# A change to a kernel

A Trainium2 kernel in raw Bass. Each change is traced through the code before it is run; then its result is given, and at the end why.

## The inputs

The reference program's inputs, by name, type and shape:

~~~text
L0_attn_x: float32 [4, 512, 256]
L0_attn_Wq: float32 [256, 256]
L0_attn_Wk: float32 [256, 256]
L0_attn_Wv: float32 [256, 256]
L0_attn_Wo: float32 [256, 256]
L0_ffn_gate_w: float32 [16, 256]
L0_ffn_expert_gate_up: float32 [16, 352, 256]
L0_ffn_expert_down: float32 [16, 256, 176]
L0_ffn_shared_gate_up: float32 [1408, 256]
L0_ffn_shared_down: float32 [256, 704]
L0_ffn_shared_gate_vec: float32 [1, 256]
~~~

## The kernel

This version passes the check below. Parts that the changes do not touch are left out, as marked.

~~~python
import math
from contextlib import ExitStack
import concourse.bass as bass
from concourse import mybir
P = 128
B, S, D = 4, 512, 256
H, DH = 16, 16
TB = S // P
NT = B * TB
KT = D // P
E, K, I, SI = 16, 4, 176, 704
EPS = 1e-5
SLOTS = 6
SR = SLOTS * DH
MR = 3
QR = SR + MR
OCT = 8
# ... lines 18 to 21 left out
FHALF = SI % P
LCOLS = KT * 2 * I + D
SCOLS = LCOLS + D
WCOLS = SCOLS + LCOLS
PAGES = (B * S * K - E) // P + E
TWO_ONES = 1.0 + 0x3F80 / 2 ** 23
ORDER_S = [0, B - 1, 1, 2]
XROW = D + E + 1
# ... lines 30 to 36 left out
COUNTED = ("cst", "cst16", "before", "pages", "fresh", "place", "ends", "delta", "idx")
# ... lines 38 to 52 left out
BF16 = mybir.dt.bfloat16
SLOTS_OF = {0: (0, 0, 0, 1, 2, 1), 1: (1, 2, 0, 0, 0, 1)}
MAXU = [(0, 0, 8, 4), (1, 0, 4, 2), (1, 4, 4, 2)] + [(i, h, 2, 1) for i in (2, 3) for h in range(0, OCT, 2)]
# ... lines 56 to 62 stand in the diff
def second_half(item):
    return item[0] in ("score", "pv", "copy", "norm") and item[1] >= QUAD // 2 or item == ("turn1", 1)
def users_of(item):
    return A_USERS.get(item[0]) or M_USERS.get(item[0]) or P_USERS.get(item[0], "")
def apart(eng):
    eng.nop(nofuse=True)
ORDER = [
# ... lines 70 to 80 left out
    ("pv", 0, 1), ("mput", 2), ("score", 1, 0), ("score", 1, 1), ("v", 0), ("add",), ("pv", 0, 2), ("score", 1, 2),
    ("high", 2), ("copy", 0), ("max", 1, 7), ("split", 2), ("high", 3), ("pv", 0, 3), ("score", 1, 3), ("max", 1, 8),
    ("v", 1), ("mid", 2), ("mput", 3), ("pv", 1, 0), ("score", 1, 4), ("xn2",), ("max", 1, 9), ("max", 1, 10),
# ... lines 84 to 109 stand in the diff
    ("score", 2, 3), ("max", 0, 4), ("max", 0, 5), ("max", 0, 6), ("pv", 2, 0), ("max", 0, 7), ("score", 2, 4),
    ("max", 0, 8), ("pv", 2, 1), ("score", 2, 5), ("max", 0, 9), ("max", 0, 10), ("score", 3, 0), ("score", 3, 1),
    ("msplit", 0), ("pv", 2, 2), ("pv", 2, 3), ("score", 3, 2), ("copy", 2), ("score", 3, 3), ("max", 1, 0),
# ... lines 113 to 131 left out
        self.items, self.start, self.past = items, start, past
        n = {k: 0 for k in ("a", "aA", "aD", "p", "pA", "pD")}
        self.index, self.upto, self.order = {}, {}, {"a": [], "p": []}
        for item in items:
# ... lines 136 to 153 left out
A_RING, P_RING = 3, 1
def segments():
    start, out = FREE, []
    past = None
    for items in [P_ORDER, AP_ORDER] + [ORDER] * (B - 2) + [AM_ORDER, T_ORDER]:
        seg = past = Segment(items, start, past)
# ... lines 160 to 166 stand in the diff
        def sem(name):
            return ctx.enter_context(nc.semaphore(name))
        a_ps = ctx.enter_context(nc.psum_tensor("a_ps", [P, A_RING, 2, 512], F32))
# ... lines 170 to 174 left out
        xrow = t["xrow"]
        wo_hi, wo_lo, gw_hi, gw_lo = t["wo_hi"], t["wo_lo"], t["gw_hi"], t["gw_lo"]
        causal = sb("causal", [P, P], BF16)
        rope = sb("rope", [P, 2, S])
        wqkv_hi = sb("wqkv_hi", [P, KT, 3 * D], F32R)
        wqkv_lo = sb("wqkv_lo", [P, KT, 3 * D], F32R)
        assert t["choice_base"] + t["choice_bytes"] <= nc.sbuf_base
        probs = sb("probs", [P, 4, 1024])
        QT = sb("QT", [P, 2, H, S], BF16)
        KTt = sb("KTt", [P, 2, H, S], BF16)
# ... lines 185 to 187 left out
        xn = sb("xn", [P, 2, D])
        xT_hi = sb("xT_hi", [P, KT, S], F32R)
        xT_lo = sb("xT_lo", [P, KT, S], F32R)
        rot = sb("rot", [P, 2, S])
        assert nc.sbuf_base <= t["chosen_base"]
        rest = sb("rest", [P, 2, S])
        parts = sb("parts", [P, 2, 3, S], BF16)
# ... lines 195 to 199 left out
        att = sb("att", [P, S])
        rsum = sb("rsum", [P, 2, TB, QUAD])
        attn = sb("attn", [P, TB, P])
        stats = sb("stats", [P, NT, 6])
        mv = sb("mv", [P, NT, 2])
        rs = sb("rs", [P, NT])
        neg = sb("neg", [P, NT])
        shift = sb("shift", [P, NT])
# ... lines 208 to 211 left out
        mrs = sb("mrs", [P, TB])
        mshift = sb("mshift", [P, TB])
# ... lines 214 to 231 stand in the diff
        var_ready = sem("var_ready")
        root_step = sem("root_step")
        root_ready = sem("root_ready")
# ... lines 235 to 241 left out
        zeros_set = sem("zeros_set")
        ids_in_sem = sem("ids_in_sem")
        mix_ready = sem("mix_ready")
        xn_ready = sem("xn_ready")
        a_ready = sem("a_ready")
        a_act = sem("a_act")
        a_dve = sem("a_dve")
# ... lines 249 to 251 left out
        roped = sem("roped")
        high_ready = sem("high_ready")
        rest_ready = sem("rest_ready")
        mid_ready = sem("mid_ready")
        low_ready = sem("low_ready")
        put_in = [sem(f"put_in{i}") for i in range(2)]
# ... lines 258 to 267 left out
        ws_qkv = staged[:, 0:KT * 3 * D].rearrange("p (k n) -> p k n", k=KT)
        ws_wo = staged[:, KT * 3 * D:KT * 4 * D].rearrange("p (k n) -> p k n", k=KT)
        ws_gw = staged[:, KT * 4 * D:KT * (4 * D + P)].rearrange("p (k n) -> p k n", k=KT)
# ... lines 271 to 277 left out
        def wait_act(eng, seg, item):
            eng.wait_ge(act_used[ring_of(seg, item)], seg.used("A", item))
        def wait_dve(eng, seg, item):
            eng.wait_ge(dve_used[ring_of(seg, item)], seg.used("D", item))
        def unit(seg, item):
            ring, n = seg.index[item]
            return (seg.start[ring] + n) % (A_RING if ring == "a" else P_RING)
        def wait_unit(eng, seg, item):
# ... lines 286 to 291 stand in the diff
                    eng.dma_start(to[s + SLOTS * (c % 2):SR:2 * SLOTS, p % 2], parts[:, c % 2, part]).then_inc(put_in[c % 2], 16)
        def run(eng, emit):
            for n, seg in enumerate(segments()):
# ... lines 295 to 300 stand in the diff
            return ap.rearrange("p (h d) -> p h d", d=DH)
# ... lines 302 to 314 stand in the diff
                rows = slice(j * ZPAGES * P, min(PAGES, (j + 1) * ZPAGES) * P)
                half = t["acc"][1 + j // 4]
                tiles = slice(j % 4 * ZACC * P, min(NT + 1, (j % 4 + 1) * ZACC) * P)
                for to, n in ((t["xs"][rows, :], XROW), (half[tiles, :], D)):
                    count = to.shape[0] // P
                    sp.dma_start(to.rearrange("(n p) d -> p n d", p=P),
                                 zeros[:, 0:n].unsqueeze(1).to_broadcast([P, count, n])).then_inc(t["xs_zeroed"], 16)
            def emit(seg, item, a, p, m):
                kind = item[0]
                if kind == "mturn":
                    g = item[1]
                    sp.wait_ge(a_act, seg.at("aA", item))
                    for part in range(MR):
                        sp.dma_start(QT[SR + part:SR + part + 1, a % 2, g * OCT:(g + 1) * OCT, :],
                                     nT[part * OCT:(part + 1) * OCT, :]).then_inc(nrows_in[g], 16)
                    if a == 0 and g == 0:
                        sp.wait_ge(zeros_set, 3)
                        sp.dma_start(t["acc"][0][NT * P:, :], zeros[:, 0:D]).then_inc(t["xs_zeroed"], 16)
                    zero(2 * a + g)
                elif kind == "hput":
                    c = item[1]
                    sp.wait_ge(high_ready, p * 4 + c + 1)
                    if p >= 2:
                        sp.wait_ge(a_ready, seg.at("a", ("score", QUAD - 1, len(SCU) - 1)))
                    lay(sp, c, p, 0)
                elif kind == "mput":
                    c = item[1]
                    sp.wait_ge(mid_ready, p * 4 + c + 1)
                    lay(sp, c, p, 1)
                    sp.wait_ge(low_ready, p * 4 + c + 1)
                    lay(sp, c, p, 2)
                elif kind == "consts":
                    sp.wait_ge(v_moved, B)
                    for j in range(1, SH):
                        sp.dma_start(t["raw_w"][:, j - 1], wsh_in[j]).then_inc(t["raw_in"][j], 16)
                    sp.wait_ge(a_dve, seg.past.at("aD", ("lturn",)))
                    sp.dma_start(t["cst"][:], cst_in).then_inc(t["cst_in"], 16)
                    sp.dma_start(t["cst16"][:], cst16_in).then_inc(t["cst_in"], 16)
# ... lines 353 to 355 left out
        def _(pool):
            def scales(n):
                c = slice(n * TB, (n + 1) * TB)
                pool.wait_ge(var_ready, n + 1)
                pool.tensor_scalar(rs[:, c], mv[:, c, 1], EPS, None, ALU.add).then_inc(scale_step, 1)
                pool.tensor_scalar(neg[:, c], mv[:, c, 0], -1.0, None, ALU.mult).then_inc(scale_step, 1)
                pool.wait_ge(scale_step, 2 * n + 1)
                pool.tensor_tensor(rs[:, c], rs[:, c], power[:, 0:TB], ALU.pow).then_inc(root_step, 1)
                pool.wait_ge(root_step, n + 1)
                pool.wait_ge(scale_step, 2 * n + 2)
                pool.tensor_tensor(shift[:, c], neg[:, c], rs[:, c], ALU.mult).then_inc(root_ready, 1)
# ... lines 367 to 369 left out
            pool.memset(zeros[:], 0.0).then_inc(zeros_set, 1)
# ... lines 371 to 378 left out
            pool.memset(V[:, :, :, DH:2 * DH], 1.0).then_inc(ones_set, 1)
            pool.wait_ge(ones_set, 1)
# ... lines 381 to 404 stand in the diff
                    pool.tensor_scalar(mrs[:], mmv[:, :, 1], EPS, None, ALU.add).then_inc(mscale_step, 1)
                    pool.tensor_scalar(mneg[:], mmv[:, :, 0], -1.0, None, ALU.mult).then_inc(mscale_step, 1)
                    pool.wait_ge(mscale_step, 2 * n - 1)
                    pool.tensor_tensor(mrs[:], mrs[:], power[:, 0:TB], ALU.pow).then_inc(mroot_step, 1)
                    pool.wait_ge(mroot_step, n)
                    pool.wait_ge(mscale_step, 2 * n)
                    pool.tensor_tensor(mshift[:], mneg[:], mrs[:], ALU.mult).then_inc(mroot_ready, 1)
                elif kind == "score":
                    q, u = item[1:]
                    j, h0, nh = SCU[u]
                    pool.wait_ge(a_act, seg.at("aA", item))
                    w = S - j * P
                    pr = probs[:, (q * len(SCU) + u) % 4, 0:nh * w].rearrange("p (h n) -> p h n", h=nh)[:, :, 0:P]
                    pool.affine_select(out=pr, in_=pr, pattern=[[0, nh], [1, P]], compare_op=ALU.is_ge,
                                       fill=0.0, base=0, channel_multiplier=-1).then_inc(masked, 1)
                elif kind == "zero":
                    pool.memset(t["count"][:], 0.0).then_inc(t["count_zeroed"], 1)
            run(pool, emit)
# ... lines 423 to 430 stand in the diff
                if kind == "xn" and p:
                    s = item[1]
                    if s == 0:
                        act.wait_ge(root_ready, p + 1)
# ... lines 435 to 446 stand in the diff
                        ins = nc.scalar.activation(mix[:, s, :], mix[:, s, :], ACT.Identity, bias=mshift[:, s:s + 1],
                                                   scale=mrs[:, s:s + 1])
                    ins.then_inc(mix_scaled, 1)
                elif kind == "xn2":
                    act.wait_ge(mroot_ready, m * 2 + 2)
                    for s in range(TB):
                        row = m * TB + s
                        ins = nc.scalar.activation(xrow[:, row, 0:D], x_all[:, row, :], ACT.Identity,
                                                   bias=mshift[:, s:s + 1], scale=mrs[:, s:s + 1])
                    ins.then_inc(mix_ready, 1)
                elif kind == "turn":
                    wait_unit(act, seg, item)
                    cols = slice(item[1] * P, (item[1] + 1) * P)
# ... lines 460 to 466 left out
                                   ).then_inc(act_used[ring_of(seg, item)], 1)
                elif kind == "high":
# ... lines 469 to 485 stand in the diff
                elif kind == "mturn":
                    wait_unit(act, seg, item)
# ... lines 488 to 491 left out
                    nc.scalar.copy(nT[:], a16[0:MR * OCT, unit(seg, item), 0:S]).then_inc(a_act, 1)
                elif kind == "score":
# ... lines 494 to 506 left out
                    nc.scalar.activation(dst, src, ACT.Exp, scale=float(DH) ** -0.5).then_inc(a_act, 1)
                elif kind == "copy":
                    n = item[1]
                    act.wait_ge(pv_done, (a * QUAD + n + 1) * TB)
                    if n % 2 == 0 and a * QUAD + n:
                        wait_unit(act, seg.past if n else seg, ("norm", (n - 1) % QUAD))
                    elif n % 2:
                        wait_unit(act, seg, ("norm", n - 1))
                    nc.scalar.copy(att[:], att_ps[:]).then_inc(att_copied, 1)
                elif kind == "turn1":
                    wait_unit(act, seg, item)
                    nc.scalar.copy(attT_hi[:, item[1], :], a_ps[:, unit(seg, item), 0, :]).then_inc(a_act, 1)
# ... lines 519 to 522 left out
                elif kind == "turn2":
                    wait_unit(act, seg, item)
                    nc.scalar.copy(x2T_hi[:], a_ps[:, unit(seg, item)]).then_inc(a_act, 1)
                elif kind == "logit":
                    wait_unit(act, seg, item)
                    nc.scalar.copy(logT[:], a_ps[:, unit(seg, item), 0, :]).then_inc(a_act, 1)
# ... lines 529 to 531 left out
        @block.vector
        def _(dve):
            x_all = t["x"]
            dve.nop(nofuse=True).then_inc(a_dve, 1)
            def statistics(n):
                tiles = range(n * TB, (n + 1) * TB)
                dve.wait_ge(x_in_sem[n], 16)
                for i in tiles:
                    ins = nc.vector.bn_stats(stats[:, i, :], x_all[:, i, :])
                ins.then_inc(stat_step, 1)
                dve.wait_ge(stat_step, n + 1)
                for i in tiles:
# ... lines 544 to 552 stand in the diff
                    ins = nc.vector.bn_stats(mstats[:, s, :], rows[:, s, :])
                ins.then_inc(mstep, 1)
                dve.wait_ge(mstep, before + 1)
# ... lines 556 to 558 left out
            def emit(seg, item, a, p, m):
                kind = item[0]
                if kind == "xn":
                    s = item[1]
# ... lines 563 to 576 stand in the diff
                    cols = slice(s * P, (s + 1) * P)
                    nc.vector.tensor_tensor(xT_lo[:, :, cols], place(seg, item)[:, 0:KT * P].rearrange(
                        "p (k n) -> p k n", k=KT), xT_hi[:, :, cols].bitcast(F32), ALU.subtract
                                            ).then_inc(dve_used[ring_of(seg, item)], 1)
                elif kind == "blk":
# ... lines 582 to 584 left out
                    if c % 2 == 0 and n:
                        dve.wait_ge(low_ready, n)
                    ps = place(seg, item)
                    nc.vector.tensor_tensor(rot[:, c % 2], ps, rope[:, 0], ALU.mult)
                    nc.vector.tensor_tensor(rest[:, 1 - c % 2], ps, rope[:, 1], ALU.mult
                                            ).then_inc(dve_used[ring_of(seg, item)], 1)
                elif kind == "split":
# ... lines 592 to 605 stand in the diff
                    i, h0, nh, hb = MAXU[u]
                    src = a_ps[:, unit(seg, item), :, 0:hb * (i + 1) * P].rearrange("p b (h n) -> p b h n", h=hb)
                    h = g * OCT + h0
                    nc.vector.tensor_reduce(nmax[:, i, h:h + nh].rearrange("p (b h) -> p b h", h=hb), src,
                                            AX.X, ALU.max, negate=True).then_inc(a_dve, 1)
                elif kind == "msplit":
# ... lines 612 to 614 left out
                    dve.wait_ge(a_dve, seg.at("aD", ("max", g, len(MAXU) - 1)))
                    nc.vector.tensor_copy(nparts[:, :, g, 0, :], nmax[:, :, o]).then_inc(nparts_step, 1)
                    dve.wait_ge(nparts_step, base + 1)
                    nc.vector.tensor_tensor(nrest[:, :, o], nmax[:, :, o], nparts[:, :, g, 0, :],
                                            ALU.subtract).then_inc(nparts_step, 1)
# ... lines 620 to 622 left out
                    nc.vector.tensor_tensor(nparts[:, :, g, 2, :], nrest[:, :, o], nparts[:, :, g, 1, :],
                                            ALU.subtract).then_inc(nparts_ready, 1)
                elif kind == "norm":
                    n = item[1]
                    wait_unit(dve, seg, item)
                    if n % 2 == 0 and a * QUAD + n:
                        wait_unit(dve, seg.past if n else seg, ("turn1", 0 if n else 1))
# ... lines 630 to 670 left out
        def _(pe):
            pe.wait_ge(pool_const, 6)
            def take(seg, item):
                ring, n = seg.index[item]
                size = A_RING if ring == "a" else P_RING
                used = {"A": a_act if ring == "a" else p_act, "D": a_dve if ring == "a" else p_dve}
                first, n = (seg, n - size) if n >= size else (seg.past, n - size)
                if first and first.order[ring]:
                    old = first.order[ring][n]
                    for who in users_of(old):
                        pe.wait_ge(used[who], first.at(ring + who, old))
                return unit(seg, item)
            def emit(seg, item, a, p, m):
                kind = item[0]
                if kind == "turn":
                    s = item[1]
                    pe.wait_ge(xn_ready, p * TB + s + 1)
# ... lines 688 to 702 stand in the diff
                    for k in range(KT):
                        ins = products(nc, to, (wqkv_hi[:, k, cols], wqkv_lo[:, k, cols]),
                                       (xT_hi[:, k, :], xT_lo[:, k, :]), k == 0, k == KT - 1)
                    ins.then_inc(ready[ring_of(seg, item)], 1)
                elif kind == "v":
                    s = item[1]
# ... lines 709 to 715 stand in the diff
                    for k in range(KT):
                        ins = products(nc, to[:, 0:D], (xT_hi[:, k, rows], xT_lo[:, k, rows]),
                                       (wqkv_hi[:, k, 2 * D:3 * D], wqkv_lo[:, k, 2 * D:3 * D]), k == 0, k == KT - 1)
# ... lines 719 to 730 stand in the diff
                    for n in range(nh):
                        h = g * OCT + h0 + n
# ... lines 733 to 740 left out
                    ins.then_inc(a_ready, 1)
                elif kind == "mturn":
# ... lines 743 to 748 left out
                    ins.then_inc(a_ready, 1)
                elif kind == "score":
# ... lines 751 to 756 stand in the diff
                    for n in range(nh):
                        h = q * QUAD + h0 + n
# ... lines 759 to 761 left out
                    ins.then_inc(a_ready, 1)
# ... lines 763 to 794 left out
                elif kind == "wo":
                    pe.wait_ge(a_dve, seg.at("aD", ("turn1", 1)))
                    r = take(seg, item)
                    for s in range(TB):
                        cols = slice(s * P, (s + 1) * P)
# ... lines 800 to 831 left out
def products(nc, out, left, right, first, last):
    for i, (l, r) in enumerate(((0, 0), (0, 1), (1, 0))):
        ins = nc.tensor.matmul(out, left[l], right[r], start=first and i == 0, stop=last and i == 2)
    return ins
# ... lines 836 to 847 left out
def route(nc, dve, t, link, part):
    logit, xrow = t["logit"], t["xrow"]
# ... lines 850 to 868 left out
        ins = nc.vector.max(top[:, i, :], prob[:, i, :])
# ... lines 870 to 889 left out
def combination(nc, t, link, part):
    xrow = t["xrow"]
# ... lines 892 to 901 left out
def ranks(nc, pe, t, to, part):
    o = PARTS[part]
    n = o.stop - o.start
    cst16, mask16 = t["cst16"], t["mask16"]
# ... lines 906 to 910 left out
        ins = nc.tensor.matmul(to[:, (i + 1) * E:(n + 1) * E].rearrange("p (n e) -> p n e", e=E),
                               cst16[:, 1, :],
                               mask16[:, o.start + i, :].unsqueeze(1).to_broadcast([P, n - i, E]),
                               start=False, stop=i == n - 1, skip_group_check=True)
    ins.then_inc(t["rank_ready"], 1)
def filled(nc, dve, t, link, part, counts):
    cst, cmp, pages = t["cst"], t["cmp"], t["pages"]
# ... lines 918 to 923 left out
    cmp, before = t["cmp"], t["before"]
# ... lines 925 to 931 left out
        ins = nc.vector.max(top[:, i, :], key[:, i, :])
    link(ins)
    nc.vector.tensor_scalar(idx[:, o, :], top[:, o, 0:K], -1.0, None, ALU.add).then_inc(t["idx_ready"], 1)
def first_slots(nc, dve, t, link, rank0):
    cst, cmp, before, pages, rank = (t[k] for k in ("cst", "cmp", "before", "pages", "rank"))
# ... lines 937 to 957 left out
    where = delta[:, 0, :].unsqueeze(1).to_broadcast([P, n, E])
# ... lines 959 to 962 left out
def ffn_block(nc, t, wsh_in, wex_in, out):
    with ExitStack() as ctx:
        def sb(name, shape, dt=F32):
            return ctx.enter_context(nc.sbuf_tensor(name, shape, dt))
        def sem(name):
            return ctx.enter_context(nc.semaphore(name))
        def pb(name, shape):
            return ctx.enter_context(nc.psum_tensor(name, shape, F32))
# ... lines 971 to 975 left out
        x_all, xrow, ident, ident16, logit = t["x"], t["xrow"], t["ident"], t["ident16"], t["logit"]
        rank_read, idx_ready = t["rank_read"], t["idx_ready"]
        xs, acc = t["xs"], t["acc"]
        ctx.enter_context(nc.sbuf_tensor("choice", [P, t["choice_bytes"]], mybir.dt.uint8))
# ... lines 980 to 991 left out
        ctx.enter_context(nc.sbuf_tensor("w_rest", [P, w_top - nc.sbuf_base], mybir.dt.uint8))
# ... lines 993 to 1004 left out
        xT_hi = nc.alloc_sbuf_tensor_at("rxT_hi", [P, 2, KT, P], F32R, offset=at)
        xT_lo = nc.alloc_sbuf_tensor_at("rxT_lo", [P, 2, KT, P], F32R, offset=at + 2 * D * 4)
        assert at + 4 * D * 4 <= t["row_base"] + NT * XROW * 4
        late = sb("late", [P, 3, TB, E])
        assert nc.sbuf_base == t["chosen_base"]
        ctx.enter_context(nc.sbuf_tensor("chosen", [P, t["chosen_bytes"]], mybir.dt.uint8))
# ... lines 1011 to 1020 left out
        ctx.enter_context(nc.sbuf_tensor("counted", [P, t["counted_bytes"]], mybir.dt.uint8))
        cst, before, pages, fresh, place, ends, delta, idx = (t[k] for k in COUNTED if k != "cst16")
# ... lines 1023 to 1034 left out
        mv = sb("ymv", [P, NT, 2])
        rs = sb("yrs", [P, NT])
        shift = sb("yshift", [P, NT])
# ... lines 1038 to 1620 left out
        def _(pe):
# ... lines 1622 to 1630 left out
            for s in range(TB):
                cols = slice(s * P, (s + 1) * P)
# ... lines 1633 to 1636 left out
            def gate_up(n):
# ... lines 1638 to 1642 left out
                for half, ps in ((0, gate_ps), (1, up_ps))[0:1 if j == SH - 1 else 2]:
                    for c in range(KT):
                        cols = slice((half * KT + c) * P, (half * KT + c + 1) * P)
# ... lines 1646 to 1657 left out
            for n in range(NSTEP):
# ... lines 1659 to 1697 left out
                for s in range(TB):
                    cols = slice(s * P, (s + 1) * P)
# ... lines 1700 to 1711 left out
            for p in range(PAGES + 2):
# ... lines 1713 to 1737 left out
                if 0 <= q < PAGES:
# ... lines 1739 to 1741 left out
                    else:
                        pe.wait_ge(y_copied, B)
                    to = y_ps[:, q % 2 * 2, :]
# ... lines 1745 to 1760 left out
            for a in (1, 2, 0):
                pe.wait_ge(total_in[a], 16)
                for i in range(PARTS[1].start, PARTS[1].stop):
# ... lines 1764 to 1770 stand in the diff
        t = {"x": sb("x_all", [P, NT, D]), "ident": sb("ident", [P, P]), "ident16": sb("ident16", [P, P], BF16),
             "logit": sb("logit", [P, NT, GC]), "row_base": nc.sbuf_base, "xrow": sb("xrow", [P, NT, XROW]),
             "raw0": sb("raw0", [P, GU + D]), "w_base": nc.sbuf_base}
        for name, cols in (("attT", S), ("wo", D), ("gw", P)):
# ... lines 1775 to 1800 left out
            t[base + "_bytes"] = at - t[base + "_base"]
        t["links"] = 0
# ... lines 1803 to 1809 stand in the diff
    import numpy as np
    import concourse.bacc as bacc
# ... lines 1812 to 1814 left out
    x = tiles_of_rows(np.asarray(L0_attn_x).reshape(B * S, D), NT)
    def by_pairs(w):
# ... lines 1817 to 1822 stand in the diff
    gw[:, E:GC] = np.asarray(L0_ffn_shared_gate_vec).T
    gw = tiles_of_rows(gw, KT)
# ... lines 1825 to 1831 stand in the diff
    wsh = []
    for part in range(2):
# ... lines 1834 to 1837 left out
    wsh = np.ascontiguousarray(np.concatenate(wsh, axis=2))
    gate_up = np.asarray(L0_ffn_expert_gate_up).transpose(0, 2, 1)
    down = np.asarray(L0_ffn_expert_down).transpose(0, 2, 1)
    wex = np.zeros((E, P, SCOLS), np.float32)
# ... lines 1842 to 1846 left out
    ids = np.arange((NT + 1) * P, dtype=np.int32).reshape(NT + 1, P).T
    ids = np.ascontiguousarray(ids)
    cst = np.zeros((P, 2 * E + 1 + E * E), np.float32)
# ... lines 1850 to 1852 left out
    cst[:, E] = np.arange(P)
    cst16 = np.stack([np.triu(np.ones((P, P), np.float32), 1), np.ones((P, P), np.float32)], axis=1)
# ... lines 1855 to 1861 stand in the diff
    out = nc.dram_tensor("out_dram", (P, NT, D), F32, kind="ExternalOutput").ap()
    build(nc, out=out, **args)
# ... lines 1864 to 1866 left out
~~~

## The check

Each version is built for the chip and then run in the instruction-level simulator with its race detector on. The run must end, and the outputs must be finite and agree with the reference within bounds. A version can fail by a data race, a semaphore race, a deadlock, NaN or inf, wrong values, a read of memory that it has not written, or a refusal by the build. The simulator fills memory that was never written with NaN and refuses most reads of bytes that still belong to an earlier tile.

## Change 1, to the kernel above

~~~diff
--- before.py
+++ after.py
@@ -56,7 +56,7 @@
 SCU = [(0, 0, 2), (0, 2, 2), (1, 0, 2), (1, 2, 2), (2, 0, 4), (3, 0, 4)]
 SC_LAST = [1, 3, 4, 5]
 A_USERS = {"max": "D", "mturn": "A", "score": "A", "norm": "D", "turn1": "AD"}
-P_USERS = {"turn": "AD", "blk": "D", "v": "A"}
+P_USERS = {"turn": "AD", "blk": "D", "pair": "D", "v": "A"}
 M_USERS = {"wo": "A", "turn2": "AD", "logit": "A", "lturn": "D"}
 P_KINDS = {"xn", "turn", "blk", "v", "rot", "high", "split", "mid", "hput", "mput"}
 M_KINDS = {"wo", "stat", "mscale", "add", "xn2", "turn2", "logit", "lturn"}
@@ -84,26 +84,27 @@
     ("score", 1, 5), ("mid", 3), ("pv", 1, 1), ("v", 2), ("split", 3), ("msplit", 1), ("pv", 1, 2), ("norm", 0),
     ("turn2",), ("copy", 1), ("pv", 1, 3), ("mturn", 1), ("v", 3), ("norm", 1), ("logit",), ("turn1", 0), ("lturn",),
 ]
+P_ORDER = [
+    ("low", 0), ("xn", 0), ("xn", 1), ("xn", 2), ("xn", 3), ("turn", 0), ("turn", 1), ("turn", 2), ("turn", 3),
+    ("low", 1), ("next",), ("low", 2), ("pair", 0), ("low", 3), ("pair", 1), ("rot", 0), ("high", 0), ("hput", 0), ("rot", 1), ("split", 0),
+    ("mid", 0), ("mput", 0), ("high", 1), ("hput", 1), ("split", 1), ("mid", 1), ("mput", 1), ("pair", 2), ("pair", 3), ("low", 4),
+    ("v", 0), ("v", 1), ("v", 2), ("v", 3),
+]
 AP_ORDER = [
-    ("hput", 0), ("xn", 0), ("xn", 1), ("turn", 0), ("xn", 2), ("hput", 1), ("turn", 1), ("xn", 3), ("turn", 2),
-    ("rot", 0), ("turn", 3), ("blk", 0), ("max", 0, 0), ("max", 0, 1), ("high", 0), ("blk", 1), ("vmove",),
-    ("max", 0, 2), ("max", 0, 3), ("high", 1), ("max", 0, 4), ("max", 0, 5), ("max", 0, 6), ("v", 0), ("max", 0, 7),
-    ("max", 0, 8), ("rot", 1), ("max", 0, 9), ("max", 0, 10), ("mput", 0), ("mid", 0), ("split", 0), ("msplit", 0),
-    ("max", 1, 0), ("split", 1), ("max", 1, 1), ("mturn", 0), ("blk", 2), ("mid", 1), ("max", 1, 2), ("score", 0, 0),
-    ("score", 0, 1), ("mput", 1), ("blk", 3), ("score", 0, 2), ("score", 0, 3), ("max", 1, 3), ("rot", 2),
-    ("pv", 0, 0), ("score", 0, 4), ("max", 1, 4), ("pv", 0, 1), ("score", 0, 5), ("max", 1, 5), ("rot", 3),
-    ("score", 1, 0), ("high", 2), ("max", 1, 6), ("max", 1, 7), ("score", 1, 1), ("max", 1, 8), ("pv", 0, 2),
-    ("high", 3), ("pv", 0, 3), ("score", 1, 2), ("v", 1), ("mid", 2), ("score", 1, 3), ("copy", 0), ("hput", 2),
-    ("split", 2), ("hput", 3), ("mid", 3), ("split", 3), ("max", 1, 9), ("v", 2), ("mput", 2), ("max", 1, 10),
-    ("score", 1, 4), ("msplit", 1), ("mput", 3), ("pv", 1, 0), ("pv", 1, 1), ("score", 1, 5), ("norm", 0),
-    ("mturn", 1), ("pv", 1, 2), ("pv", 1, 3), ("copy", 1), ("v", 3), ("norm", 1), ("turn1", 0),
-]
-P_ORDER = [
-    ("xn", 0), ("xn", 1), ("hput", 0), ("mput", 0), ("hput", 1), ("xn", 2), ("xn", 3), ("turn", 0), ("rot", 0),
-    ("turn", 1), ("turn", 2), ("turn", 3), ("blk", 0), ("high", 0), ("mput", 1), ("rot", 1), ("high", 1), ("mid", 0),
-    ("mid", 1), ("blk", 1), ("v", 0), ("rot", 2), ("high", 2), ("split", 0), ("hput", 2), ("hput", 3), ("rot", 3),
-    ("split", 1), ("blk", 2), ("blk", 3), ("v", 1), ("mid", 2), ("split", 2), ("mput", 2), ("mput", 3), ("v", 2),
-    ("split", 3), ("v", 3), ("high", 3), ("mid", 3),
+    ("late", "rot", 2), ("late", "high", 2), ("late", "hput", 2), ("xn", 0), ("max", 0, 0), ("late", "split", 2),
+    ("late", "rot", 3), ("xn", 1), ("max", 0, 1), ("late", "high", 3), ("late", "hput", 3), ("turn", 0),
+    ("late", "mid", 2), ("late", "mput", 2), ("late", "split", 3), ("max", 0, 2), ("late", "mid", 3),
+    ("late", "mput", 3), ("max", 0, 3), ("turn", 1), ("xn", 2), ("max", 0, 4), ("max", 0, 5), ("xn", 3), ("turn", 2),
+    ("max", 0, 6), ("max", 0, 7), ("turn", 3), ("max", 0, 8), ("max", 0, 9), ("max", 0, 10), ("msplit", 0),
+    ("max", 1, 0), ("blk", 0), ("mturn", 0), ("vmove",), ("max", 1, 1), ("blk", 1), ("max", 1, 2), ("rot", 0),
+    ("high", 0), ("v", 0), ("split", 0), ("score", 0, 0), ("rot", 1), ("score", 0, 1), ("hput", 0), ("mid", 0),
+    ("high", 1), ("max", 1, 3), ("score", 0, 2), ("mput", 0), ("split", 1), ("score", 0, 3), ("hput", 1), ("mid", 1),
+    ("max", 1, 4), ("pv", 0, 0), ("score", 0, 4), ("mput", 1), ("max", 1, 5), ("pv", 0, 1), ("score", 0, 5), ("blk", 2),
+    ("max", 1, 6), ("score", 1, 0), ("max", 1, 7), ("blk", 3), ("score", 1, 1), ("rot", 2), ("pv", 0, 2), ("max", 1, 8),
+    ("pv", 0, 3), ("high", 2), ("score", 1, 2), ("v", 1), ("rot", 3), ("copy", 0), ("hput", 2), ("split", 2),
+    ("score", 1, 3), ("max", 1, 9), ("high", 3), ("mid", 2), ("max", 1, 10), ("hput", 3), ("split", 3), ("mput", 2),
+    ("score", 1, 4), ("msplit", 1), ("v", 2), ("mid", 3), ("mput", 3), ("pv", 1, 0), ("pv", 1, 1), ("score", 1, 5),
+    ("norm", 0), ("mturn", 1), ("pv", 1, 2), ("pv", 1, 3), ("copy", 1), ("v", 3), ("norm", 1), ("turn1", 0),
 ]
 AM_ORDER = [
     ("max", 0, 0), ("score", 2, 0), ("max", 0, 1), ("score", 2, 1), ("max", 0, 2), ("score", 2, 2), ("max", 0, 3),
@@ -160,7 +161,7 @@
         start = seg.after()
         out.append(seg)
     return out
-def attention_block(nc, t, x_in, wqkv_in, wo_in, gw_in, rope_in, ids_in, wsh_in, cst_in, cst16_in):
+def attention_block(nc, t, x_in, wqkv_in, wpair_in, wo_in, gw_in, rope_in, ids_in, wsh_in, cst_in, cst16_in):
     with ExitStack() as ctx:
         def sb(name, shape, dt=F32):
             return ctx.enter_context(nc.sbuf_tensor(name, shape, dt))
@@ -214,18 +215,36 @@
         power = sb("power", [P, NT])
         logT = sb("logT", [P, S])
         assert nc.sbuf_base <= t["counted_base"]
+        x2T_base = nc.sbuf_base
         x2T_hi = sb("x2T_hi", [P, KT, S], F32R)
         x2T_lo = sb("x2T_lo", [P, KT, S], F32R)
         assert t["counted_base"] + t["counted_bytes"] <= nc.sbuf_base
         zeros = sb("zeros", [P, XROW])
         ids = sb("ids", [P, NT + 1], mybir.dt.int32)
+        sin_signed = att
+        w0_hi = nc.alloc_sbuf_tensor_at("w0_hi", [P, 2, KT, 4, P], F32R, offset=t["row_base"])
+        w0_lo = nc.alloc_sbuf_tensor_at("w0_lo", [P, 2, KT, 4, P], F32R, offset=t["row_base"] + 2 * KT * 4 * P * 4)
+        assert 2 * 2 * KT * 4 * P <= NT * XROW
+        ws_pair = QT[:, 1].rearrange("p h s -> p (h s)").bitcast(F32)[:, 0:2 * KT * 4 * P].rearrange(
+            "p (g k w n) -> p g k w n", g=2, k=KT, w=4)
+        late_rot = nc.alloc_sbuf_tensor_at("late_rot", [P, 2, 2, S], F32, offset=t["w_base"])
+        late_parts = nc.alloc_sbuf_tensor_at("late_parts", [P, 2, 3, S], BF16, offset=x2T_base)
+        rots = [rot[:, 0], rot[:, 1], late_rot[:, 0, 0], late_rot[:, 0, 1]]
+        rests = [rest[:, 0], rest[:, 1], late_rot[:, 1, 0], late_rot[:, 1, 1]]
+        parted = [parts[:, 0], parts[:, 1], late_parts[:, 0], late_parts[:, 1]]
+        xns = [xn[:, 0, :], xn[:, 1, :], attn[:, 0:2, :].rearrange("p a n -> p (a n)"),
+               attn[:, 2:4, :].rearrange("p a n -> p (a n)")]
+        def own(p, c):
+            return c % 2 if p else c
+        def xn_at(p, s):
+            return xns[s % 2 if p else s]
         x_in_sem = [sem(f"x_in{c}") for c in range(B)]
         rope_in_sem = sem("rope_in_sem")
-        wqkv_in_sem = sem("wqkv_in_sem")
+        pair_in_sem = sem("pair_in_sem")
+        late_pair_in_sem = sem("late_pair_in_sem")
         mix_in_sem = sem("mix_in_sem")
         pool_const = sem("pool_const")
         ones_set = sem("ones_set")
-        late_ones_set = sem("late_ones_set")
         w_hi = sem("w_hi")
         w_lo = sem("w_lo")
         stat_step = sem("stat_step")
@@ -286,6 +305,13 @@
             ring = seg.index[item][0]
             eng.wait_ge(ready[ring], seg.at(ring, item))
         def lay(eng, c, p, part):
+            if p == 0:
+                to = KTt if c % 2 else QT
+                for s in range(SLOTS):
+                    if SLOTS_OF[c % 2][s] == part:
+                        eng.dma_start(to[s:SR:SLOTS, 0, c // 2 * OCT:(c // 2 + 1) * OCT], parted[c][:, part]
+                                      ).then_inc(put_in[c // 2], 16)
+                return
             to = KTt if c >= 2 else QT
             for s in range(SLOTS):
                 if SLOTS_OF[c // 2][s] == part:
@@ -295,6 +321,9 @@
                 p = n if n < B else None
                 m = n - 2 if n > 1 else None
                 for item in seg.items:
+                    if item[0] == "late":
+                        emit(seg.past, item[1:], None, 0, None)
+                        continue
                     a = n - 2 if second_half(item) else n - 1 if n > 0 else None
                     emit(seg, item, a, p, m)
         def heads(ap):
@@ -302,13 +331,17 @@
         @block.sync
         def _(sp):
             sp.dma_start(t["x"][:, 0:TB, :], x_in[:, 0:TB, :]).then_inc(x_in_sem[0], 16)
-            sp.dma_start(ws_qkv, wqkv_in).then_inc(wqkv_in_sem, 16)
-            sp.dma_start(rope[:], rope_in).then_inc(rope_in_sem, 16)
+            sp.dma_start(ws_pair[:, 0], wpair_in[:, 0]).then_inc(pair_in_sem, 16)
+            sp.dma_start(rope[:, 0], rope_in[:, 0, :]).then_inc(rope_in_sem, 16)
+            sp.dma_start(sin_signed[:], rope_in[:, 2, :]).then_inc(rope_in_sem, 16)
+            sp.dma_start(ws_pair[:, 1], wpair_in[:, 1]).then_inc(late_pair_in_sem, 16)
+            sp.dma_start(ws_qkv, wqkv_in).then_inc(mix_in_sem, 16)
+            sp.dma_start(ws_wo, wo_in).then_inc(mix_in_sem, 16)
+            sp.dma_start(ws_gw, gw_in).then_inc(mix_in_sem, 16)
+            sp.dma_start(rope[:, 1], rope_in[:, 1, :]).then_inc(x_in_sem[1], 16)
             for c in range(1, B):
                 sp.dma_start(t["x"][:, c * TB:(c + 1) * TB, :], x_in[:, c * TB:(c + 1) * TB, :]
                              ).then_inc(x_in_sem[c], 16)
-            sp.dma_start(ws_wo, wo_in).then_inc(mix_in_sem, 16)
-            sp.dma_start(ws_gw, gw_in).then_inc(mix_in_sem, 16)
             sp.dma_start(ids[:], ids_in).then_inc(ids_in_sem, 16)
             sp.dma_start(t["raw0"][:], wsh_in[0]).then_inc(t["raw0_in"], 16)
             def zero(j):
@@ -381,24 +414,33 @@
             pool.memset(KTt[SR:P, 0, :, :].rearrange("p h s -> p (h s)").bitcast(F32), TWO_ONES).then_inc(ones_set, 1)
             pool.wait_ge(ones_set, 2)
             scales(0)
-            pool.wait_ge(ids_in_sem, 16)
-            pool.wait_ge(zeros_set, 1)
-            pool.tensor_copy(zeros[:, XROW - 1:XROW].bitcast(mybir.dt.int32), ids[:, NT:NT + 1]).then_inc(zeros_set, 1)
-            pool.tensor_copy(xrow[:, :, XROW - 1].bitcast(mybir.dt.int32), ids[:, 0:NT]).then_inc(zeros_set, 1)
+            pool.wait_ge(root_ready, 1)
+            pool.memset(KTt[SR:P, 1, :, :].rearrange("p h s -> p (h s)").bitcast(F32), TWO_ONES).then_inc(ones_set, 1)
+            pool.wait_ge(ones_set, 3)
+            def numbers():
+                pool.wait_ge(ids_in_sem, 16)
+                pool.wait_ge(zeros_set, 1)
+                pool.tensor_copy(zeros[:, XROW - 1:XROW].bitcast(mybir.dt.int32), ids[:, NT:NT + 1]).then_inc(zeros_set, 1)
+                pool.tensor_copy(xrow[:, :, XROW - 1].bitcast(mybir.dt.int32), ids[:, 0:NT]).then_inc(zeros_set, 1)
             def emit(seg, item, a, p, m):
                 kind = item[0]
                 if kind == "rot":
                     c = item[1]
-                    wait_dve(pool, seg, ("blk", c | 1))
-                    to = rot[:, c % 2]
-                    pool.tensor_tensor(to, to, rest[:, c % 2], ALU.add if c % 2 else ALU.subtract).then_inc(roped, 1)
-                    if c == 3 and p + 1 < B:
+                    wait_dve(pool, seg, ("blk", c | 1) if p else ("pair", c))
+                    to = rots[own(p, c)]
+                    pool.tensor_tensor(to, to, rests[own(p, c)], ALU.add if c % 2 or not p else ALU.subtract
+                                       ).then_inc(roped, 1)
+                    if c == 3 and p == 0:
+                        numbers()
+                    elif c == 3 and p + 1 < B:
                         scales(p + 1)
                 elif kind == "mid":
                     c = item[1]
+                    to = parted[own(p, c)]
                     pool.wait_ge(mid_ready, p * 4 + c + 1)
-                    pool.tensor_tensor(parts[:, c % 2, 2], rest[:, c % 2], parts[:, c % 2, 1],
-                                       ALU.subtract).then_inc(low_ready, 1)
+                    pool.tensor_tensor(to[:, 2], rests[own(p, c)], to[:, 1], ALU.subtract).then_inc(low_ready, 1)
+                elif kind == "next":
+                    scales(1)
                 elif kind in ("stat", "add"):
                     n = m * 2 + (kind == "add") + 1
                     pool.wait_ge(mvar_ready, n)
@@ -423,8 +465,8 @@
         @block.scalar
         def _(act):
             act.nop(nofuse=True).then_inc(a_act, 1)
-            act.wait_ge(wqkv_in_sem, 16)
-            nc.scalar.copy(wqkv_hi[:], ws_qkv).then_inc(w_hi, 1)
+            act.wait_ge(pair_in_sem, 16)
+            nc.scalar.copy(w0_hi[:, 0], ws_pair[:, 0]).then_inc(w_hi, 1)
             x_all = t["x"]
             def emit(seg, item, a, p, m):
                 kind = item[0]
@@ -435,12 +477,12 @@
                     if s >= 2:
                         wait_unit(act, seg, ("turn", s - 2))
                     row = p * TB + s
-                    nc.scalar.activation(xn[:, s % 2, :], x_all[:, row, :], ACT.Identity, bias=shift[:, row:row + 1],
+                    nc.scalar.activation(xn_at(p, s), x_all[:, row, :], ACT.Identity, bias=shift[:, row:row + 1],
                                          scale=rs[:, row:row + 1]).then_inc(xn_ready, 1)
                 elif kind == "mid":
                     c = item[1]
                     act.wait_ge(rest_ready, p * 4 + c + 1)
-                    nc.scalar.copy(parts[:, c % 2, 1], rest[:, c % 2]).then_inc(mid_ready, 1)
+                    nc.scalar.copy(parted[own(p, c)][:, 1], rests[own(p, c)]).then_inc(mid_ready, 1)
                 elif kind == "mscale":
                     act.wait_ge(mroot_ready, m * 2 + 1)
                     for s in range(TB):
@@ -469,17 +511,21 @@
                     c = item[1]
                     n = p * 4 + c
                     act.wait_ge(roped, n + 1)
-                    if n >= 2:
+                    if p:
                         act.wait_ge(put_in[c % 2], 16 * SLOTS * (n // 2))
-                    nc.scalar.copy(parts[:, c % 2, 0], rot[:, c % 2]).then_inc(high_ready, 1)
-                    if a is None and c == 3:
-                        act.wait_ge(mix_in_sem, 32)
-                        nc.scalar.copy(wo_hi[:], ws_wo).then_inc(w_hi, 1)
-                        nc.scalar.copy(gw_hi[:], ws_gw).then_inc(w_hi, 1)
+                    nc.scalar.copy(parted[own(p, c)][:, 0], rots[own(p, c)]).then_inc(high_ready, 1)
+                elif kind == "low" and item[1] == 1:
+                    act.wait_ge(late_pair_in_sem, 16)
+                    nc.scalar.copy(w0_hi[:, 1], ws_pair[:, 1]).then_inc(w_hi, 1)
+                elif kind == "low" and item[1] == 2:
+                    act.wait_ge(mix_in_sem, 48)
+                    nc.scalar.copy(wqkv_hi[:], ws_qkv).then_inc(w_hi, 1)
+                    nc.scalar.copy(wo_hi[:], ws_wo).then_inc(w_hi, 1)
+                    nc.scalar.copy(gw_hi[:], ws_gw).then_inc(w_hi, 1)
                 elif kind == "vmove":
                     if a == 0:
-                        act.wait_ge(w_lo, 3)
-                        act.wait_ge(ones_set, 2)
+                        act.wait_ge(w_lo, 6)
+                        act.wait_ge(ones_set, 3)
                     else:
                         act.wait_ge(pv_done, a * QUAD * TB)
                     nc.scalar.copy(V[:, :, :, 0:DH], Vn[:]).then_inc(v_moved, 1)
@@ -544,9 +590,7 @@
                     ins = nc.vector.bn_aggr(mv[:, i, :], stats[:, i, :])
                 ins.then_inc(var_ready, 1)
             def weights_low(lo, staging, hi):
-                nc.vector.tensor_tensor(lo[:], staging, hi[:].bitcast(F32), ALU.subtract).then_inc(w_lo, 1)
-            nc.vector.memset(KTt[SR:P, 1, :, :].rearrange("p h s -> p (h s)").bitcast(F32), TWO_ONES
-                             ).then_inc(late_ones_set, 1)
+                nc.vector.tensor_tensor(lo, staging, hi.bitcast(F32), ALU.subtract).then_inc(w_lo, 1)
             statistics(0)
             def moments(rows, before):
                 for s in range(TB):
@@ -563,14 +607,30 @@
                     if a is None:
                         if s == 0:
                             dve.wait_ge(root_step, 1)
-                        if s >= 2:
-                            wait_unit(dve, seg, ("turn", s - 2))
-                        nc.vector.tensor_scalar(xn[:, s % 2, :], x_all[:, s, :], mv[:, s, 0:1], rs[:, s:s + 1],
+                        nc.vector.tensor_scalar(xn_at(0, s), x_all[:, s, :], mv[:, s, 0:1], rs[:, s:s + 1],
                                                 ALU.subtract, ALU.mult).then_inc(xn_ready, 1)
-                    if a is None and s == 1:
-                        dve.wait_ge(w_hi, 1)
-                        weights_low(wqkv_lo, ws_qkv, wqkv_hi)
-                        dve.wait_ge(rope_in_sem, 16)
+                elif kind == "low":
+                    n = item[1]
+                    if n < 2:
+                        dve.wait_ge(w_hi, n + 1)
+                        weights_low(w0_lo[:, n], ws_pair[:, n], w0_hi[:, n])
+                    elif n == 2:
+                        dve.wait_ge(w_hi, 5)
+                        weights_low(wo_lo[:], ws_wo, wo_hi[:])
+                        weights_low(gw_lo[:], ws_gw, gw_hi[:])
+                    else:
+                        cols = slice(2 * D, 3 * D) if n == 3 else slice(0, 2 * D)
+                        weights_low(wqkv_lo[:, :, cols], ws_qkv[:, :, cols], wqkv_hi[:, :, cols])
+                elif kind == "next":
+                    statistics(1)
+                elif kind == "pair":
+                    c = item[1]
+                    if c == 0:
+                        dve.wait_ge(rope_in_sem, 32)
+                    wait_unit(dve, seg, item)
+                    ps = a_ps[:, unit(seg, item)]
+                    nc.vector.tensor_tensor(rots[c], ps[:, 0, :], rope[:, 0], ALU.mult)
+                    nc.vector.tensor_tensor(rests[c], ps[:, 1, :], sin_signed[:], ALU.mult).then_inc(a_dve, 1)
                 elif kind == "turn":
                     s = item[1]
                     wait_act(dve, seg, item)
@@ -592,14 +652,10 @@
                     c = item[1]
                     n = p * 4 + c
                     dve.wait_ge(high_ready, n + 1)
-                    nc.vector.tensor_tensor(rest[:, c % 2], rot[:, c % 2], parts[:, c % 2, 0],
-                                            ALU.subtract).then_inc(rest_ready, 1)
-                    if c == 1 and p + 1 < B:
+                    b = own(p, c)
+                    nc.vector.tensor_tensor(rests[b], rots[b], parted[b][:, 0], ALU.subtract).then_inc(rest_ready, 1)
+                    if c == 1 and p and p + 1 < B:
                         statistics(p + 1)
-                    if a is None and c == 3:
-                        dve.wait_ge(w_hi, 3)
-                        weights_low(wo_lo, ws_wo, wo_hi)
-                        weights_low(gw_lo, ws_gw, gw_hi)
                 elif kind == "max":
                     g, u = item[1:]
                     wait_unit(dve, seg, item)
@@ -688,15 +744,27 @@
                     take(seg, item)
                     to = place(seg, item)
                     for k in range(KT):
-                        ins = nc.tensor.transpose(to[:, k * P:(k + 1) * P], xn[:, s % 2, k * P:(k + 1) * P],
+                        ins = nc.tensor.transpose(to[:, k * P:(k + 1) * P], xn_at(p, s)[:, k * P:(k + 1) * P],
                                                   ident[:])
                     ins.then_inc(ready[ring_of(seg, item)], 1)
+                elif kind == "pair":
+                    c = item[1]
+                    wait_act(pe, seg, ("turn", TB - 1))
+                    wait_dve(pe, seg, ("turn", TB - 1))
+                    pe.wait_ge(w_lo, c // 2 + 1)
+                    r = take(seg, item)
+                    for swapped in range(2):
+                        for k in range(KT):
+                            w = c % 2 * 2 + swapped
+                            ins = products(nc, a_ps[:, r, swapped, :], (w0_hi[:, c // 2, k, w], w0_lo[:, c // 2, k, w]),
+                                           (xT_hi[:, k, :], xT_lo[:, k, :]), k == 0, k == KT - 1)
+                    ins.then_inc(a_ready, 1)
                 elif kind == "blk":
                     c = item[1]
                     wait_act(pe, seg, ("turn", TB - 1))
                     wait_dve(pe, seg, ("turn", TB - 1))
-                    if a is None:
-                        pe.wait_ge(w_lo, 1)
+                    if p == 1 and c == 0:
+                        pe.wait_ge(w_lo, 6)
                     take(seg, item)
                     to = place(seg, item)
                     cols = slice(c * P, (c + 1) * P)
@@ -709,7 +777,7 @@
                     wait_act(pe, seg, ("turn", s))
                     wait_dve(pe, seg, ("turn", s))
                     if a is None:
-                        pe.wait_ge(w_lo, 1)
+                        pe.wait_ge(w_lo, 5)
                     take(seg, item)
                     to = place(seg, item)
                     rows = slice(s * P, (s + 1) * P)
@@ -719,12 +787,11 @@
                     ins.then_inc(ready[ring_of(seg, item)], 1)
                 elif kind == "max":
                     g, u = item[1:]
-                    if g == 0 and u == 0:
+                    if u == 0 and a == 0:
+                        pe.wait_ge(put_in[g], 16 * SLOTS * 2)
+                    elif u == 0 and g == 0:
                         for i in range(2):
                             pe.wait_ge(put_in[i], 16 * SLOTS * 2 * (a + 1))
-                        pe.wait_ge(ones_set, 2)
-                        pe.wait_ge(late_ones_set, 1)
-                        pe.wait_ge(w_lo, 3)
                     r = take(seg, item)
                     i, h0, nh, hb = MAXU[u]
                     w = (i + 1) * P
@@ -751,6 +818,9 @@
                     q, u = item[1:]
                     if u == 0:
                         pe.wait_ge(nrows_in[q * QUAD // OCT], (a + 1) * 16 * MR)
+                        if a == 0 and q == 0:
+                            pe.wait_ge(ones_set, 3)
+                            pe.wait_ge(w_lo, 6)
                     r = take(seg, item)
                     j, h0, nh = SCU[u]
                     w = S - j * P
@@ -1764,7 +1834,7 @@
                     ins = identity(i, a, a == 1 and i % 2 == 0)
                     if a == 0 and i % 2:
                         ins.then_inc(pe_summed, 1)
-def build(nc, x, wqkv, wo, gw, rope, ids, wsh, wex, cst, cst16, out):
+def build(nc, x, wqkv, wpair, wo, gw, rope, ids, wsh, wex, cst, cst16, out):
     with ExitStack() as ctx:
         def sb(name, shape, dt=F32):
             return ctx.enter_context(nc.sbuf_tensor(name, shape, dt))
@@ -1803,7 +1873,7 @@
         for name in ("centred", "exp_ready", "sig_ready", "mask_ready", "step_done", "cst_in", "rank_ready", "rank_read",
                      "idx_ready", "count_zeroed", "out_stored"):
             t[name] = ctx.enter_context(nc.semaphore(name))
-        attention_block(nc, t, x, wqkv, wo, gw, rope, ids, wsh, cst, cst16)
+        attention_block(nc, t, x, wqkv, wpair, wo, gw, rope, ids, wsh, cst, cst16)
         ffn_block(nc, t, wsh, wex, out)
 def kernel(L0_attn_x, L0_attn_Wq, L0_attn_Wk, L0_attn_Wv, L0_attn_Wo, L0_ffn_gate_w, L0_ffn_expert_gate_up,
            L0_ffn_expert_down, L0_ffn_shared_gate_up, L0_ffn_shared_down, L0_ffn_shared_gate_vec):
@@ -1817,6 +1887,11 @@
         return w.reshape(D, H, DH // 2, 2).transpose(0, 3, 2, 1).reshape(D, D)
     wqkv = tiles_of_rows(np.concatenate([by_pairs(np.asarray(L0_attn_Wq).T), by_pairs(np.asarray(L0_attn_Wk).T),
                                          np.asarray(L0_attn_Wv).T], axis=1), KT)
+    def by_groups(w):
+        w = w.reshape(D, 2, OCT, DH // 2, 2).transpose(0, 1, 3, 4, 2)
+        return np.stack([w, w[:, :, :, ::-1]], axis=2).reshape(D, 2, 2, P)
+    wpair = np.concatenate([by_groups(np.asarray(L0_attn_Wq).T), by_groups(np.asarray(L0_attn_Wk).T)], axis=2)
+    wpair = np.ascontiguousarray(wpair.reshape(KT, P, 2, 4, P).transpose(1, 2, 0, 3, 4))
     wo = tiles_of_rows(np.asarray(L0_attn_Wo).T, KT)
     gw = np.zeros((D, P), np.float32)
     gw[:, 0:E] = np.asarray(L0_ffn_gate_w).T
@@ -1825,7 +1900,9 @@
     inv = np.float32(10000.0) ** (-np.arange(0, DH, 2, dtype=np.float32) / np.float32(DH))
     angle = np.arange(S, dtype=np.float32)[:, None] * inv[None, :]
     rope = np.stack([np.cos(angle), np.sin(angle)]).transpose(2, 0, 1)
-    rope = np.ascontiguousarray(np.repeat(rope, H, axis=0)).astype(np.float32)
+    rope = np.repeat(rope, H, axis=0)
+    signed = np.where(np.arange(P) // OCT % 2 == 0, -1.0, 1.0).astype(np.float32)[:, None] * rope[:, 1]
+    rope = np.ascontiguousarray(np.concatenate([rope, signed[:, None]], axis=1)).astype(np.float32)
     sg = np.asarray(L0_ffn_shared_gate_up).reshape(2, SI, D)
     fill = np.zeros((P, D), np.float32)
     full = SI - FHALF
@@ -1855,7 +1932,7 @@
     cst16 = np.ascontiguousarray(cst16).astype(np.dtype("bfloat16"))
     nc = bacc.Bacc("TRN2", target_bir_lowering=False, num_devices=1)
     arrays, args = {}, {}
-    for name, a in (("x", x), ("wqkv", wqkv), ("wo", wo), ("gw", gw), ("rope", rope), ("ids", ids), ("wsh", wsh), ("wex", wex),
+    for name, a in (("x", x), ("wqkv", wqkv), ("wpair", wpair), ("wo", wo), ("gw", gw), ("rope", rope), ("ids", ids), ("wsh", wsh), ("wex", wex),
                     ("cst", cst), ("cst16", cst16)):
         arrays[f"in_{name}_dram"] = a
         args[name] = nc.dram_tensor(f"in_{name}_dram", a.shape, mybir.dt.from_np(a.dtype), kind="ExternalInput").ap()
~~~

### Trace

1. Diff, hunk by hunk.
 - `P_USERS` gains `"pair": "D"`.
 - `P_ORDER` and `AP_ORDER` are rewritten. The prologue uses `low`, `next` and `pair`. Chunks 2 and 3 of tile 0 finish as `("late", ...)` items in `AP_ORDER`.
 - New buffers: `w0_hi`/`w0_lo` over `xrow`, `ws_pair` over `QT[:, 1]`, `late_rot` at `w_base`, `late_parts` over x2T, `sin_signed = att`, and `xns` over `attn`.
 - Semaphores: `wqkv_in_sem` and `late_ones_set` go; `pair_in_sem` and `late_pair_in_sem` come.
 - `lay` gets a p == 0 branch, and `run` unpacks `late`.
 - SP loads are reordered. `rope` is split into three planes, and one plane is counted on `x_in_sem[1]`.
 - Pool: the `KTt` slot 1 memset moves here, the id writes move into `numbers()`, and `rot`/`mid` are indexed by `own`.
 - Act: copies of `w0_hi`, then of wqkv, wo and gw in `low` 2.
 - DVE: `low`, `next` and `pair`; `statistics(1)` moves into `next`.
 - PE: `pair`, and changed waits in `blk`, `v`, `max` and `score`.
 - Host: `wpair` and a signed sine plane.

2. Sizes. `ws_pair` takes 2·2·4·128 = 2048 floats, 8192 bytes. `QT[:, 1]` holds 16·512·2 = 16384 bytes per partition. `w0_hi` and `w0_lo` together take 4096 floats against NT·XROW = 16·273 = 4368. `late_parts` takes 2·3·512·2 = 6144 bytes against 8192 for the two x2T tensors. These fit. The extent of the tensors at `w_base` is left out.

3. Does the host layout agree with the new `lay`? `by_groups` orders columns as group, frequency, parity, head, so row (2f + parity)·8 + h holds dimension 2f + parity of head h. The destination `to[s:SR:SLOTS, 0, c // 2 * OCT:...]` walks 16 partitions, then 8 heads, in the same order. The cosine row is p // 16 = f. The sign is −1 where p // 8 is even, which matches x_even·cos − x_odd·sin, and `rot` uses ALU.add for p == 0. The values agree.

4. Weight counts. `w_hi` goes 1 (`w0_hi[:, 0]`), 2 (`low` 1), then 5 after the three copies of `low` 2. DVE waits `n + 1`, that is 1 and 2, and then 5. `w_lo` goes 1, 2, 4 (wo and gw), 5 (the V columns), 6. `pair` waits `c // 2 + 1`, `v` waits 5, and `blk` at p == 1, `vmove` and the first `score` wait 6. Each count matches its producer. `mix_in_sem` has three DMAs and its wait is 48, the full total.

5. Does `pair` use the ring it names? PE increments `a_ready` and DVE increments `a_dve`, while the kind sits in `P_USERS`. The lines of `Segment` that choose the ring are left out. `blk` already goes through `ring_of` and `place`, so the ring is chosen per segment. Ring `a` in the first segment would suit `pair`. No fault is shown here.

6. Reuse of `QT[:, 1]`. Its first overwrite is a put at p = 1, after `high` 0, which follows `rot` and `blk` 0. PE enters that `blk` only after `pe.wait_ge(w_lo, 6)`, so both `w0_lo` subtractions have read `ws_pair`, and they in turn waited for the Act copies. Closed.

7. `xrow` against `w0`. `numbers()` writes the id column after `late rot 3`, which first waits for `("pair", 3)` on DVE. That pair read the last product PE formed from `w0`. SP's `zeros_set` wait of 3 lies at `mturn` with a == 0, and `numbers()` precedes it on Pool. Closed.

8. `put_in` counts. At p = 0, chunks 0 and 1 give `put_in[0]` 12 DMAs, 192, and chunks 2 and 3 give `put_in[1]` 192. PE waits 16·6·2 = 192 on `put_in[g]`. At p = 1, `high` 0 waits `put_in[0]` ≥ 192 and `high` 1 waits `put_in[1]` ≥ 192 before any p = 1 put is issued. `high` 2 waits 288 on `put_in[0]`, being 192 + 96. Each wait asks for everything issued so far. `blk` 0 waits `low_ready` ≥ 4, so the late chunks are done with `rot` and `rest`.

9. Loads on SP. The two planes on `rope_in_sem` make 32, and `pair` 0 waits 32. The third plane is
 `sp.dma_start(rope[:, 1], rope_in[:, 1, :]).then_inc(x_in_sem[1], 16)`
 and the loop `for c in range(1, B)` then starts `x` tile 1 with `.then_inc(x_in_sem[c], 16)`. For c = 1 this is the same semaphore, so two DMAs are in flight on `x_in_sem[1]`, with a total of 32.

10. Who waits on it? `statistics(n)` has `dve.wait_ge(x_in_sem[n], 16)`, and no hunk alters that line. `next` calls `statistics(1)`, so the wait asks for 16 out of 32. Does anything earlier on DVE force both loads to have landed? Before `next` come `low` 0, `xn`, `turn` and `low` 1. Their printed waits are on `w_hi`, `root_step` and the ring counters, and through Act they reach `pair_in_sem` and `late_pair_in_sem`. None covers `rope[:, 1]` or `x` tile 1.

11. Could queue order rescue it? The Trainium skill's DMA page says completion is not FIFO per issuing engine, and warns that two DMAs in flight on one semaphore can let a wait pass on a mixture of their increments. So 16 may come from the rope plane alone, from the tile alone, or from parts of both. If it comes from rope, `bn_stats(stats[:, i, :], x_all[:, i, :])` for i = 4..7 reads bytes the x DMA has not written. If it comes from x, `rope[:, 1]`, first read by `blk` of tile 1, has no other printed wait on its own semaphore. Even if completion were in order, the rope load is issued first and would meet the wait without x.

12. Do other tiles share this? Tiles 0, 2 and 3 have one DMA of 16 each, so their wait is exact. Only index 1 is short.

13. Remaining places. `KTt[SR:P, 1]` is set before `ones_set` 3, which the first `score` and `vmove` await. `sin_signed` is overwritten by `copy` 0 in `AP_ORDER`, behind `pv`, long after the `pair` reads. `xns[2:4]` lies in `attn`, whose use comes at `norm`. The `late` chunks keep the order 2, 3 on `roped`, `high_ready`, `rest_ready`, `mid_ready` and `low_ready`, so no cycle appears.

14. Weighing. The certain fault is the wait of 16 on a semaphore that two unordered DMAs each raise by 16. It is met in the prologue, at `next`. The unordered read of `x` tile 1 follows from it and would be a data race if the semaphore check did not speak first. The forecast is a semaphore race on `x_in_sem[1]`, with a data race on `x_all` the nearest alternative.

Verdict before the run: it fails with a semaphore race (chance of passing: 5 in 100).

### Result

The version failed with a semaphore race.

~~~text
SemaphoreRace: DVE (I-1303) waits for semaphore $119 x_in1 >= 16, which can be met by SP (I-87) (incremented it to 16) and also by SP (I-88) (incremented it to 32): on hardware the wait may pass after either.
~~~

## Trying a fix

Steps 9 to 11 found it. DVE (I-1303) waits in `statistics(1)` for x_in1 >= 16; SP (I-87) is the `rope[:, 1]` load, reaching 16, and SP (I-88) the `x` tile 1 load, reaching 32. The wait must ask for both; the other tiles keep 16.

~~~diff
--- before.py
+++ after.py
@@ -582,5 +582,5 @@
             def statistics(n):
                 tiles = range(n * TB, (n + 1) * TB)
-                dve.wait_ge(x_in_sem[n], 16)
+                dve.wait_ge(x_in_sem[n], 32 if n == 1 else 16)
                 for i in tiles:
                     ins = nc.vector.bn_stats(stats[:, i, :], x_all[:, i, :])
~~~

At 32 both loads have landed, so `bn_stats` reads a complete tile 1, and the later `blk` on DVE finds `rope[:, 1]` in place. Both loads are issued by SP without a wait, so no deadlock is added. The count adds no space. The risk is a second fault hidden behind the early wait, in the new overlays or the late chunks, or a left-out wait on the same semaphore. Chance of passing: 72 in 100.

The patched version passed the check.

The run confirms that waiting for 32 in `statistics(1)` clears the race and that no second fault shows; the patched version was not run on a chip. The patch cures the fault. The statistics of tile 1 now also wait for `rope[:, 1]`, which `bn_stats` does not read, but `blk` of tile 1 does.

## Why change 1 failed

An increment that a `wait_ge` does not count is safe when it is ordered after the wait or after the increments that the wait counts. The message shows that neither holds here: both loads are in flight without an order between them, a case that the Trainium skill's DMA page warns of. In the kernel before the change `x_in_sem[1]` carried only the x load, so a wait of 16 was exact there.

On a chip. The skill's DMA page says completion is not FIFO per issuing engine and that mixed completions can fill such a count, so `bn_stats` can read stale x bytes.

The trace in hindsight. Step 8 has two false clauses, neither of which bears on the forecast. The late chunks 2 and 3 never use `rot` and `rest`: at p = 0 `own` gives them `late_rot`, and chunks 0 and 1 use `rot` and `rest`; a count of 4 on `low_ready` covers all four chunks, so the reuse is still safe. Nor does `high` 1 wait before any p = 1 put is issued, since `hput` 0 needs only `high_ready` at 5; its wait precedes the p = 1 puts on `put_in[1]`, which is enough. Steps 9 and 10 decided it. Step 5 rested on the left-out ring choice in `Segment`, step 2 left the extent at `w_base` open, and step 8 used an `n` of `blk` whose lines are left out. The patched version keeps all of that code and passes, which settles those doubts for the simulator only. Its one changed line also removes the unordered read of x tile 1 that step 14 ranked second.

To carry over. When a change hangs one more DMA on an existing semaphore, recount its increments and check each wait on it.
